# Shorter tail after the recurrence: both choices of the last half group placed by one scatter, routing and pair list moved earlier, gate and up products over four PSUM banks

A Trainium2 kernel in raw Bass, reviewed for correctness before it was run.

## The reference

~~~python
import numpy as np
import jax
import jax.numpy as jnp
def _softmax(x, axis=-1):
    return jax.nn.softmax(x, axis=axis)
def _gelu(x):
    return jax.nn.gelu(x, approximate=True)
def _silu(x):
    return jax.nn.silu(x)
def _sigmoid(x):
    return jax.nn.sigmoid(x)
def _layernorm(x, axis=-1, eps=1e-05):
    m = jnp.mean(x, axis=axis, keepdims=True)
    v = jnp.var(x, axis=axis, keepdims=True)
    return (x - m) / jnp.sqrt(v + eps)
def _scatter_add(tgt, idx, src, axis=0):
    return tgt.at[idx].add(src)
def _segment_sum(src, seg, n):
    return jax.ops.segment_sum(src, seg, n)
kernel_name = 'mk_adaln_ffn_d1_seqx_r4_4a0a41'
def setup_inputs(seed: int=0):
    np.random.seed(seed)
    _w = jnp.asarray
    def _rec_inputs():
        import jax
        import jax.numpy as jnp
        _rk = jax.random.key(seed)
        x = -7.109e-05 + 0.9999 * jax.random.normal(jax.random.fold_in(_rk, 1), (2, 1024, 256), jnp.float32)
        _lenS = 1024 - jax.random.randint(jax.random.fold_in(_rk, 7), (2,), 0, max(1, 1024 // 4) + 1, jnp.int32)
        _lenS2 = 1024 - jax.random.randint(jax.random.fold_in(_rk, 8), (2,), 0, max(1, 1024 // 4) + 1, jnp.int32)
        cond_1024 = 0.00191187 + 0.999416 * jax.random.normal(jax.random.fold_in(_rk, 11), (2, 256), jnp.float32)
        return (x, cond_1024)
    x, cond_1024 = _rec_inputs()
    def _L0_cond_setup():
        import jax, jax.numpy as jnp
        import numpy as np
        N, T, D, H = (64, 64, 256, 256)
        key = jax.random.key(seed)
        k1, k2, k3, k4 = jax.random.split(key, 4)
        x = jax.random.normal(k1, (N, T, D), dtype=jnp.float32)
        h0 = jax.random.normal(k2, (N, H), dtype=jnp.float32)
        Wx = jax.random.normal(k3, (D, H), dtype=jnp.float32) / jnp.sqrt(jnp.float32(D))
        Wh = jax.random.normal(k4, (H, H), dtype=jnp.float32) / jnp.sqrt(jnp.float32(H))
        b = jnp.zeros((H,), dtype=jnp.float32)
        return {'x': x, 'h0': h0, 'Wx': Wx, 'Wh': Wh, 'b': b}
    _L0_cond_all = _L0_cond_setup()
    _L0_cond_in = {k: v for k, v in _L0_cond_all.items() if k in ('Wx', 'Wh', 'b')}
    del _L0_cond_all
    def _L0_ffn_setup():
        import jax, jax.numpy as jnp
        import numpy as np
        B, S, H = (2, 512, 256)
        E, I, K = (8, 1024, 2)
        def _moe_forward(x, gate_w, wg, wu, wd):
            b, s, h = x.shape
            x_flat = x.reshape(-1, h)
            logits = x_flat @ gate_w.T
            top_v, top_i = jax.lax.top_k(logits, K)
            probs = jax.nn.softmax(top_v.astype(jnp.float32), axis=-1).astype(logits.dtype)
            one_hot = jax.nn.one_hot(top_i, E, dtype=probs.dtype)
            combine = jnp.einsum('tk,tke->et', probs, one_hot)
            def body(acc, ws):
                wge, wue, wde, we = ws
                hidden = jax.nn.silu(x_flat @ wge.T) * (x_flat @ wue.T)
                return (acc + we[:, None] * (hidden @ wde.T), None)
            out, _ = jax.lax.scan(body, jnp.zeros_like(x_flat), (wg, wu, wd, combine))
            return out.reshape(b, s, h)
        key = jax.random.key(seed)
        ks = jax.random.split(key, 5)
        scale_h = 1.0 / np.sqrt(H)
        scale_i = 1.0 / np.sqrt(I)
        x = jax.random.normal(ks[0], (B, S, H), dtype=jnp.float32)
        gate_w = jax.random.normal(ks[1], (E, H), dtype=jnp.float32) * scale_h
        wg = jax.random.normal(ks[2], (E, I, H), dtype=jnp.float32) * scale_h
        wu = jax.random.normal(ks[3], (E, I, H), dtype=jnp.float32) * scale_h
        wd = jax.random.normal(ks[4], (E, H, I), dtype=jnp.float32) * scale_i
        return {'x': x, 'gate_w': gate_w, 'wg': wg, 'wu': wu, 'wd': wd}
    _L0_ffn_all = _L0_ffn_setup()
    _L0_ffn_in = {k: v for k, v in _L0_ffn_all.items() if k in ('gate_w', 'wg', 'wu', 'wd')}
    del _L0_ffn_all
    return {'x': x, 'cond_1024': cond_1024, 'L0_cond_Wx': _L0_cond_in['Wx'], 'L0_cond_Wh': _L0_cond_in['Wh'], 'L0_cond_b': _L0_cond_in['b'], 'L0_ffn_gate_w': _L0_ffn_in['gate_w'], 'L0_ffn_wg': _L0_ffn_in['wg'], 'L0_ffn_wu': _L0_ffn_in['wu'], 'L0_ffn_wd': _L0_ffn_in['wd']}
def reference(x, cond_1024, L0_cond_Wx, L0_cond_Wh, L0_cond_b, L0_ffn_gate_w, L0_ffn_wg, L0_ffn_wu, L0_ffn_wd):
    import jax
    import jax.numpy as jnp
    def _L0_cond_ref(x, h0, Wx, Wh, b):
        import jax, jax.numpy as jnp
        import numpy as np
        N, T, D, H = (64, 64, 256, 256)
        xW = jnp.einsum('ntd,dh->nth', x, Wx) + b
        def step(prev_h, xw_t):
            next_h = jnp.tanh(xw_t + prev_h @ Wh)
            return (next_h, next_h)
        _, hs = jax.lax.scan(step, h0, jnp.swapaxes(xW, 0, 1))
        return jnp.swapaxes(hs, 0, 1)
    def _L0_ffn_ref(x, gate_w, wg, wu, wd):
        import jax, jax.numpy as jnp
        import numpy as np
        B, S, H = (2, 512, 256)
        E, I, K = (8, 1024, 2)
        def _moe_forward(x, gate_w, wg, wu, wd):
            b, s, h = x.shape
            x_flat = x.reshape(-1, h)
            logits = x_flat @ gate_w.T
            top_v, top_i = jax.lax.top_k(logits, K)
            probs = jax.nn.softmax(top_v.astype(jnp.float32), axis=-1).astype(logits.dtype)
            one_hot = jax.nn.one_hot(top_i, E, dtype=probs.dtype)
            combine = jnp.einsum('tk,tke->et', probs, one_hot)
            def body(acc, ws):
                wge, wue, wde, we = ws
                hidden = jax.nn.silu(x_flat @ wge.T) * (x_flat @ wue.T)
                return (acc + we[:, None] * (hidden @ wde.T), None)
            out, _ = jax.lax.scan(body, jnp.zeros_like(x_flat), (wg, wu, wd, combine))
            return out.reshape(b, s, h)
        return _moe_forward(x, gate_w, wg, wu, wd)
    x = x + _L0_ffn_ref(_L0_cond_ref(x, cond_1024, L0_cond_Wx, L0_cond_Wh, L0_cond_b), L0_ffn_gate_w, L0_ffn_wg, L0_ffn_wu, L0_ffn_wd)
    return x
_drawn_inputs = setup_inputs
def setup_inputs(seed=0):
    import zlib
    import numpy as np
    out = dict(_drawn_inputs(seed))
    spreads = {'L0_cond_b': (0.0, 0.1)}
    factors = {}
    for name, (base, spread) in spreads.items():
        noise = np.random.default_rng([zlib.crc32(name.encode()), seed]).standard_normal(out[name].shape)
        drawn = base * np.exp(spread * noise) if base else spread * noise
        out[name] = jnp.asarray(drawn.astype(out[name].dtype))
    for name, factor in factors.items():
        out[name] = (out[name] * factor).astype(out[name].dtype)
    return out
~~~

## The kernel before

This version passed the check below.

Parts that the change does not touch are left out, as marked.

~~~python
from contextlib import ExitStack
import concourse.bass as bass
from concourse import mybir
F32 = mybir.dt.float32
F16 = mybir.dt.float16
I32 = mybir.dt.int32
ALU = mybir.AluOpType
ACT = mybir.ActivationFunctionType
AX = mybir.AxisListType
P = 128
SCALE = 16.0
NEG = -3.0e38
PAD = 8
TURN_ROWS_AT = (3, 4)
TANH_AT, RANK_AT, X_HI_AT = 12, 14, 16
LEAD = 3
TICKS = 19
FIRST = 32
START, PERIOD, HALF_T = 208 + FIRST, 24, 12
R = 64
WIDE, WIDE_FIRST = 30, 6
FRONT_AT = range(FIRST + 25, FIRST + 121, 12)
UNITS, FIRST_UNITS, FIRST_STEPS = 14, 24, 6
SILU_AT, HI_AT = (2, 8), (5, 11)
MUL_AT, LO_AT = (4, 10), (6, 0)
YT_AT, WEIGH_AT, X_OUT_AT = 12, (15, 18), (21, 22)
Y_TURN_AT, X_TURN_AT = (13, 14), (19, 20)
SLICE_AT, TAKE_AT, SHIFT_AT, PASS_AT = (7, 8, 9, 11), 19, (13, 14), 15
ADD_AT, SCATTER_AT = (16, 22), (0, 6, 12)
EXTRA = 2
LAST_SCATTERS = (-6, -1)
def build(nc, xT, x, h0T, wx, wh, bias, gateT, w_all, tok0, out):
    B, T, D = x.shape
    H = wh.shape[0]
    E = gateT.shape[2]
    KC = H // P
    TOK = B * T
    STEPS = P // B
    N = T + FIRST
    NBLK = -(-N // STEPS)
    WCOL = w_all.shape[2]
    INNER = WCOL // (3 * KC)
    IC = INNER // P
    HC = IC // 2
    GU = KC * 2 * INNER
    QW = HC * R
    CHUNK = 512
    NCH = E * WCOL // CHUNK
    RING = 4
    REGION = TOK + P
    ROWP = H + PAD
    RT = 22
    NPAIR = (N - START) // PERIOD
    DYN = NPAIR + EXTRA
    J = E // 2
    W = 2 * TOK // R + J
    WL = W + 1
    BIG = 1.0e6
    SEEDS = -(-STEPS // 3) * 2 * B
# ... lines 60 to 62 left out
    rows_dram = nc.dram_tensor("expert_rows", (E * REGION, ROWP), F32, kind="Internal").ap()
# ... lines 64 to 72 left out
    def rows_at(blk):
        return [tt for tt in range(5, STEPS) if not busy_act(blk * STEPS + tt)][:4]
    def late(blk):
        return max(1, rows_at(blk)[3] + 1 - RANK_AT)
    def first(blk):
        return 0 if blk else FIRST
    def x_hi_at(blk):
        if blk == 0:
            return FIRST + 3
        copies = rows_at(blk)
        at = [tt for tt in range(X_HI_AT, STEPS) if tt not in copies and not busy_act(blk * STEPS + tt)][0]
        assert at + 2 + 36 <= STEPS - LEAD
        return at
    def scatter_steps(blk):
        n = blk * STEPS + TICKS + 1 + late(blk)
        if blk == NBLK - 1:
            return [max(n, N + k) for k in LAST_SCATTERS]
        return [m for m in range(n, n + 2 * PERIOD) if (m - START) % PERIOD in SCATTER_AT][:2]
    def count_step(blk):
        return scatter_steps(blk)[0] - 1 if blk == NBLK - 1 else scatter_steps(blk)[1] - 3
    def scattered(groups):
        return 32 * groups
    def halves(blk):
        return 1 if blk == 1 else 0 if blk == NBLK else None
    def slice_step(p):
        return START + (p - 1) * PERIOD + SLICE_AT[0]
    def counted(p):
        n = slice_step(p)
        return sum(count_step(blk) < n for blk in range(1, NBLK))
    with ExitStack() as ctx:
        def sb(name, shape, dt):
            return ctx.enter_context(nc.sbuf_tensor(name, shape, dt))
        def ps(name, shape, dt):
            return ctx.enter_context(nc.psum_tensor(name, shape, dt))
        def sem(name):
            return ctx.enter_context(nc.semaphore(name))
# ... lines 109 to 193 left out
        wx_sb = stage[:, 2, :].rearrange("p (k n) -> p k n", k=2)
        gate_sb = stage[:, 1, 0:2 * E].rearrange("p (k e) -> p k e", k=2)
        bank = [ps(f"bank{n}", [P, 512], F32) for n in range(8)]
        xw = bank[0:3]
        p_g, p_u = bank[3], bank[4]
        p_y = bank[5][:, 0:H]
        p_x = bank[5][:, 256:512].bitcast(F16)
        p_yT = bank[6]
        misc = bank[7]
        p_rows = misc[:, 0:H].bitcast(F16)
        p_lg = misc[:, 0:E]
        p_rank = misc[:, 256:256 + E]
        p_cnt = misc[:, 320:320 + E]
        s_wx = sem("wx_and_bias_in")
        s_wh = sem("wh_in")
        s_h0 = sem("h0_in")
        s_gate = sem("gate_and_tokens_in")
        s_x = sem("x_in")
        s_st = [sem(f"stage_in{n}") for n in range(RING)]
# ... lines 213 to 275 left out
        def two(first, second):
# ... lines 277 to 280 left out
            return bass.AP(first.tensor, first.offset, [list(rows), [step, 2], list(cols)])
        def fixed(v):
            return isinstance(v, int)
        def wide(p):
# ... lines 285 to 289 left out
        LISTED, ENDS = 13, 10
# ... lines 291 to 301 left out
        def _(sp):
# ... lines 303 to 306 left out
            sp.dma_start(gate_sb, gateT).then_inc(s_gate, 16)
            sp.dma_start(tok[:], tok0).then_inc(s_gate, 16)
            def load_x(blk):
                sp.wait_ge(s_xlo, blk)
                sp.dma_start(xt, xT[:, :, blk * P:(blk + 1) * P]).then_inc(s_x, 16)
            def load_chunk(c):
                if c >= RING:
                    sp.wait_ge(s_cl, 2 * (c - RING + 1))
                sp.dma_start(stage[:, c % RING], w_cols[:, c * CHUNK:(c + 1) * CHUNK]).then_inc(s_st[c % RING], 16)
            def load_pair(p, groups):
                sp.wait_ge(s_sc, scattered(groups))
                sp.wait_ge(s_row, p + 1 if fixed(p) else set_count)
                if not fixed(p) or p > 0:
                    sp.wait_ge(s_xtp, 2 * p if fixed(p) else turned_count)
                    sp.wait_ge(s_tk, 3 * p if fixed(p) else taken_count)
                for half in range(2):
                    row = sp.value_load(row_now[0:1, half:half + 1], min_val=0, max_val=E * REGION - R)
# ... lines 324 to 365 left out
        def _(pe):
# ... lines 367 to 375 left out
            def next_xw(blk, tt):
# ... lines 377 to 381 left out
                if 0 <= n < 36 // each:
                    for k in range(each):
                        mm = xw_mm(blk + 1, (blk * STEPS + tt + 2) % 3, n // 3 * each + k)
                    if n == 36 // each - 1:
                        mm.then_inc(s_xw, 1)
                    return each
                return 0
# ... lines 389 to 396 left out
            def ahead(n, ws):
                for w in ws:
                    for m in range(2):
                        for k in range(2):
                            mm = product(before(n, m), w, m, k, col(hi, n - 1, k))
                mm.then_inc(s_zh, 1)
            def state_products(n):
                leads = n + LEAD < N
# ... lines 405 to 407 left out
                for m in range(2):
                    for k in range(2):
# ... lines 410 to 415 left out
                        else:
                            mm = product(to, wh_hi, m, k, mv)
                mm.then_inc(s_pre, 1)
            def low_weights(n):
                for m in range(2):
                    for k in range(2):
                        mm = product(before(n, m), wh_lo, m, k, col(hi, n - 1, k))
                if seeds(n - 2):
                    mm.then_inc(s_zh, 1)
            def logits(i, g):
                if g > 0:
# ... lines 427 to 430 left out
                for k in range(2):
                    for hp, gp in ((hi, gate_hi), (hi, gate_lo), (lo, gate_hi)):
                        mm = pe.matmul(p_lg, hp[:, i, k, :], gp[:, k, :], start=(n == 0), stop=(n == 5))
                        n += 1
                mm.then_inc(s_lg, 1)
            def turn_rows(i, g, part):
                pe.wait_ge(s_rt, g * RT + 1)
                src = lo if part else hi
                for k in range(2):
                    c = part * H + k * P
                    mm = pe.transpose(p_rows[:, c:c + P], src[:, i, k, :], ident16[:])
                mm.then_inc(s_tr, 1)
            def ranks(i, g):
                pe.wait_ge(s_rows, g * 4 + 4)
                pe.wait_ge(s_rt, g * RT + 13)
                pe.matmul(p_rank, tri[:], chosen[:], start=True, stop=False)
                pe.matmul(p_rank, all1[:], seen[:, i, :], start=False, stop=True)
                pe.matmul(p_cnt, all1[:], seen[:, 1 - i, :], start=False, stop=True,
                          skip_group_check=True).then_inc(s_rk, 1)
            def route(i, g, tt):
                blk = g + 1
                if tt == 0:
                    logits(i, g)
# ... lines 454 to 461 left out
            def turn_x(p, part):
# ... lines 463 to 466 left out
                for c in range(KC * part, KC * part + KC):
                    mm = pe.transpose(p_x[:, c * P:(c + 1) * P], xrow16[:, c * P:(c + 1) * P], ident16[:])
                mm.then_inc(s_xtp, 1)
            def turn_y(p, m):
                if m == 0:
                    pe.wait_ge(s_yt, p + 1)
                    pe.wait_ge(s_xt, 2 * p + 4)
                mm = pe.transpose(p_y[:, m * P:(m + 1) * P], yT[:, m * P:(m + 1) * P], ident32[:])
                if m == 1:
                    mm.then_inc(s_yb, 1)
            def gate_up(p, half, e, up, g, n0, n1):
                q = 2 * p + half
                if n0 == 0:
                    if not up and g == 0 and half == 0:
                        pe.wait_ge(s_xt, 2 * p + 2)
                    if not fixed(q) or q or g:
                        pe.wait_ge(s_hid if up else s_sil, 2 * q + g)
                xs = x_Tb if fixed(p) and p % 2 else x_Ta
                dst = p_u if up else p_g
                cols, each = (P, HC // 2) if wide(p) else (R, HC)
                first = (2 * half + g) * each if wide(p) else g * each
                at = g * QW
                for n in range(n0, n1):
                    c, k = n // (3 * KC), n // 3 % KC
                    w, xpart = ((w_hi, k), (w_hi, KC + k), (w_lo, k))[n % 3]
                    col = k * 2 * INNER + up * INNER + (first + c) * P
                    mm = pe.matmul(dst[:, at + c * cols:at + (c + 1) * cols], w[:, e, col:col + P],
                                   xs[:, xpart, 0:P] if wide(p) else xs[:, xpart, half * R:(half + 1) * R],
                                   start=(n % (3 * KC) == 0), stop=(n % (3 * KC) == 3 * KC - 1), skip_group_check=True)
                if n1 == each * 3 * KC:
                    mm.then_inc(s_u if up else s_g, 1)
            def down(p, half, e, g, n0, n1):
                q = 2 * p + half
                if n0 == 0:
# ... lines 501 to 515 left out
                if n1 == each * 6:
                    mm.then_inc(s_d, 1)
            def keep_warm(dst, n):
                while n > 0:
                    pe.matmul(dst[:, 0:min(n, 4) * R], wh_hi[:, 0, 0:P], wh_hi_cols[:, 0:min(n, 4) * R],
# ... lines 521 to 571 left out
            for r in range(3):
                mm = pe.matmul(xw[r][:, 0:2 * P].rearrange("p (a c) -> p a c", a=2), all1[:],
                               all1[:].unsqueeze(1).to_broadcast([P, 2, P]), start=True, stop=True,
                               skip_group_check=True)
            mm.then_inc(s_bits, 1)
            for n in range(15):
                pe.matmul(bank[(3, 4, 6)[n % 3]][:].rearrange("p (a c) -> p a c", a=4), all1[:],
# ... lines 579 to 583 left out
            for r in range(3):
                for n in range(12):
                    mm = xw_mm(0, r, n)
            mm.then_inc(s_xw, 1)
            pe.wait_ge(s_whi, 2)
            pe.wait_ge(s_prep, 3)
# ... lines 590 to 592 left out
                ahead(n, (wh_hi, wh_lo) if n < FIRST + 2 else (wh_hi,))
            for n in range(FIRST, N):
                step(n // STEPS, n // STEPS % 2, n % STEPS)
            ALL = HC * 6
            def finish_pair(p, e):
                for g in range(2):
                    down(p, 1, e, g, 0, ALL)
            def both(p, half, e, g):
                for up in range(2):
                    gate_up(p, half, e, up, g, 0, ALL)
            def whole_pair(p, j, between=None):
                ea, eb = 2 * j, 2 * j + 1
                both(p, 0, ea, 0)
                for m in range(2):
                    turn_y(p - 1, m)
                both(p, 0, ea, 1)
                both(p, 1, eb, 0)
                if between is not None:
                    between()
                both(p, 1, eb, 1)
                for g in range(2):
                    down(p, 0, ea, g, 0, ALL)
                for part in range(2):
                    turn_x(p + 1, part)
                finish_pair(p, eb)
            g = NBLK - 1
            pe.wait_ge(s_next, made_before(N))
            logits(g % 2, g)
            finish_pair(NPAIR - 1, expert(NPAIR - 1, 1))
            for part in range(2):
                turn_rows(g % 2, g, part)
# ... lines 624 to 647 left out
        def _(act):
            def copy_rows(g, n):
                act.wait_ge(s_tr, g * 2 + 2)
                if n == 0 and g > 0:
                    act.wait_ge(s_sc, scattered(g))
                cols = slice((n % 2) * H, (n % 2 + 1) * H)
                act.copy(rows16[:, n // 2, cols], p_rows[:, cols]).then_inc(s_rows, 1)
            def tanh_weight(g):
                act.wait_ge(s_rt, g * RT + 10)
                act.activation(st[:, 6:7], st[:, 5:6], ACT.Tanh, scale=0.5 / SCALE).then_inc(s_tanh, 1)
            def x_out(p, part):
                act.wait_ge(s_xtp, 2 * p + 2)
                if not fixed(p):
                    act.wait_ge(s_u, 4 * p)
                elif p > 1:
                    act.wait_ge(s_u, 4 * p - 4)
                xs = x_Tb if fixed(p) and p < DYN and p % 2 else x_Ta
                act.copy(xs[:, KC * part:KC * (part + 1), :].rearrange("p c t -> p (c t)"),
                         p_x[:, KC * part * P:KC * (part + 1) * P]).then_inc(s_xt, 1)
            def silu(p, half, g):
                q = 2 * p + half
                act.wait_ge(s_g, 2 * q + g + 1)
                if not fixed(q) or q:
                    act.wait_ge(s_hlo, 2 * q + g - 1)
                act.activation(hid[:, g * QW:(g + 1) * QW], p_g[:, g * QW:(g + 1) * QW],
                               ACT.Silu, scale=1 / SCALE).then_inc(s_sil, 1)
            def hidden_hi(p, half, g):
                q = 2 * p + half
                act.wait_ge(s_hid, 2 * q + g + 1)
                if not fixed(q) or q > 1:
                    act.wait_ge(s_d, 2 * q + g - 3)
                act.copy(hT_hi[half][:, g * QW:(g + 1) * QW], hid[:, g * QW:(g + 1) * QW]).then_inc(s_hhi, 1)
            def copy_yT(p):
                act.wait_ge(s_d, 4 * p + 4)
                if not fixed(p) or p:
                    act.wait_ge(s_yb, p)
                act.copy(yT, p_yT[:, 0:2 * P]).then_inc(s_yt, 1)
# ... lines 685 to 692 left out
            def split(n):
                c, cols = n // 2, slice(n * CHUNK // 2, (n + 1) * CHUNK // 2)
                act.wait_ge(s_st[c % RING], 16 * (c // RING + 1))
                act.activation(w_hi_cols[:, cols], half_stage(n), ACT.Copy, scale=SCALE).then_inc(s_ch, 1)
            def hi_of(n, made):
                i, c = state_at(n)
                src = preact(n).rearrange("p (c b) -> p c b", c=2)
                act.activation(hi[:, i, :, c:c + B], src, ACT.Tanh, scale=1 / SCALE).then_inc(made, 1)
            def step(blk, i, tt):
                n = blk * STEPS + tt
# ... lines 703 to 705 left out
                act.wait_ge(s_pre, n - FIRST + 1)
                act.activation(h32_at(n), preact(n), ACT.Tanh, scale=1 / SCALE).then_inc(s_h32, 1)
                if n + LEAD < N:
                    hi_of(n + LEAD, s_next)
# ... lines 710 to 737 left out
            act.wait_ge(s_wx, 32)
            act.activation(wx_hi, wx_sb, ACT.Copy, scale=SCALE).then_inc(s_whi, 1)
            act.wait_ge(s_x, 16)
            act.copy(x_hi, xt).then_inc(s_xhi, 1)
            act.wait_ge(s_wh, 16)
            act.activation(wh_hi[:], wh_sb, ACT.Copy, scale=SCALE).then_inc(s_whi, 1)
            act.wait_ge(s_h0, 16)
            act.copy(hi[:, 0, :, R - B:R], h0[:]).then_inc(s_hi, 1)
            for n in range(FIRST, FIRST + LEAD):
                act.wait_ge(s_zh, n - FIRST + 1)
                hi_of(n, s_hi)
            for n in range(FIRST, N):
                step(n // STEPS, n // STEPS % 2, n % STEPS)
            def nothing(n):
                pass
            def whole_pair(p, between=nothing):
                silu(p, 0, 0)
                between(0)
                hidden_hi(p, 0, 0)
                silu(p, 0, 1)
                between(1)
                weigh(p - 1, 0)
                hidden_hi(p, 0, 1)
                silu(p, 1, 0)
                weigh(p - 1, 1)
                between(2)
                hidden_hi(p, 1, 0)
                silu(p, 1, 1)
                hidden_hi(p, 1, 1)
                for part in range(2):
                    x_out(p + 1, part)
                copy_yT(p)
            g = NBLK - 1
            def rows_and_weight(n):
                if n < 2:
                    copy_rows(g, 2 * n)
                    copy_rows(g, 2 * n + 1)
                else:
                    tanh_weight(g)
            copy_yT(NPAIR - 1)
            whole_pair(NPAIR, rows_and_weight)
            for p in range(NPAIR + 1, DYN):
                whole_pair(p)
            end = end_of_all(act)
            with act.Fori(DYN, end) as p:
                whole_pair(p)
            for half in range(2):
                weigh(end - 1, half)
        @block.vector
        def _(v):
            def present(g):
                return here[:, 0:1] if g == 0 else here[:, 1:2] if g == NBLK - 1 else None
            def route(i, g, tick):
                def done(k):
                    v.wait_ge(s_rt, g * RT + k)
                def op(o):
                    o.then_inc(s_rt, 1)
                if tick == 1:
                    v.wait_ge(s_lg, g + 1)
                    op(v.tensor_copy(lg[:], p_lg))
                if tick == 3:
                    done(1)
                    op(v.tensor_reduce(st[:, 0:1], lg[:], AX.X, ALU.max))
                if tick == 4:
                    done(2)
                    op(v.scalar_tensor_tensor(out=pick[:], in0=lg[:], scalar=st[:, 0:1], in1=rev[:],
                                              op0=ALU.is_equal, op1=ALU.mult))
                if tick == 5:
                    done(3)
                    op(v.tensor_reduce(st[:, 4:5], pick[:], AX.X, ALU.max))
# ... lines 808 to 841 left out
                if tick == 15:
                    v.wait_ge(s_rk, g + 1)
                    done(13)
                    op(v.tensor_tensor(rank[:], p_rank, base[:], ALU.add))
                if tick == 16:
                    done(14)
                    op(v.tensor_tensor_reduce(pick[:], oh1[:], rank[:], 1.0, 0.0, ALU.mult, ALU.add, st[:, 2:3]))
                if tick == 17:
                    done(15)
                    op(v.tensor_tensor_reduce(pick[:], oh2[:], rank[:], 1.0, 0.0, ALU.mult, ALU.add, st[:, 3:4]))
                    v.wait_ge(s_tanh, g + 1)
                    if g > 0:
                        v.wait_ge(s_sc, scattered(g))
                    op(v.tensor_scalar(meta[:, 0, 1:2], st[:, 6:7], 0.5 / SCALE, 0.5 / SCALE, ALU.mult, ALU.add))
                if tick == 18:
                    op(v.tensor_scalar(meta[:, 1, 1:2], st[:, 6:7], -0.5 / SCALE, 0.5 / SCALE, ALU.mult, ALU.add))
                    op(v.tensor_copy(meta[:, :, 0:1], tok[:].unsqueeze(1).to_broadcast([P, 2, 1])))
                if tick == 19:
                    done(19)
                    op(v.tensor_scalar(tok[:], tok[:], float(STEPS), None, ALU.add))
                    v.wait_ge(s_rows, g * 4 + 4)
                    part = st if halves(g + 1) is None else st[halves(g + 1) * R:(halves(g + 1) + 1) * R]
                    for k in range(2):
                        op(v.tensor_copy(slot[0:part.shape[0], k:k + 1], part[:, 2 + k:3 + k]))
            def count(g):
                v.wait_ge(s_rk, g + 1)
                v.tensor_tensor(have[:], p_cnt, base[:], ALU.add).then_inc(s_cnt, 1)
            def make_slice(p, k, es=None):
                if es is None:
                    es = slice(expert(p, 0), expert(p, 1) + 1)
                begin, limit = taken[:, es], have[:, es]
                if wide(p):
                    begin, limit = begin.to_broadcast([P, 2]), limit.to_broadcast([P, 2])
                if k == 0:
                    if not fixed(p) or p:
# ... lines 877 to 879 left out
                    if fixed(p):
                        v.wait_ge(s_cnt, NBLK if p == DYN else NBLK - 1 if p > NPAIR else counted(p))
                    v.scalar_tensor_tensor(out=upto2[:], in0=begin, scalar=float(P if wide(p) else R), in1=limit,
                                           op0=ALU.add, op1=ALU.min).then_inc(s_sl, 1)
                elif k == 1:
                    v.wait_ge(s_sl, 5 * p + 1)
                    if wide(p):
                        v.tensor_tensor(row_now[:], upto2[0:1, :], row_off[:], ALU.add).then_inc(s_row, 1)
                    else:
                        v.tensor_scalar(row_now[:], upto2[0:1, :], -float(R), None, ALU.add).then_inc(s_row, 1)
                    v.tensor_tensor(pos2[:], upto2[:], in_wide[:] if wide(p) else in_half[:], ALU.add).then_inc(s_sl, 1)
                elif k == 2:
                    v.wait_ge(s_sl, 5 * p + 2)
                    v.tensor_tensor(val2[:], pos2[:], begin, ALU.is_ge).then_inc(s_sl, 1)
                else:
                    v.wait_ge(s_sl, 5 * p + 3)
                    v.tensor_reduce(valid[:], val2[:], AX.X, ALU.add).then_inc(s_sl, 1)
                    v.tensor_copy(taken[:, es], upto2[:, 0:1] if wide(p) else upto2[:]).then_inc(s_sl, 1)
            def whole_slice(p, es=None):
# ... lines 899 to 903 left out
            def make_list(k):
                e3 = early[:, 0:J * J].rearrange("p (i j) -> p i j", i=J)
                if k == 0:
                    v.wait_ge(s_cnt, NBLK)
                    v.wait_ge(s_sl, 5 * DYN)
                    o = v.scalar_tensor_tensor(out=need[:], in0=have[:], scalar=float(R - 1), in1=taken[:],
# ... lines 910 to 926 left out
                elif k == 8:
                    o = v.scalar_tensor_tensor(out=ends2[:, 0:1], in0=ends[:, 1:2], scalar=8, in1=ends[:, 0:1],
                                               op0=ALU.logical_shift_left, op1=ALU.bitwise_or)
                elif k == 9:
                    o = v.scalar_tensor_tensor(out=ends2[:, 1:2], in0=ends[:, 2:3], scalar=16, in1=ends2[:, 0:1],
                                               op0=ALU.logical_shift_left, op1=ALU.bitwise_or)
                elif k == 10:
                    o = v.tensor_tensor(past[:], hcol[:].unsqueeze(2).to_broadcast([1, WL, J - 1]),
                                        upto[0:1, 0:J - 1].unsqueeze(1).to_broadcast([1, WL, J - 1]), ALU.is_ge)
                elif k == 11:
                    o = v.tensor_reduce(pair_at[:], past[:], AX.X, ALU.add)
                elif k == 12:
                    o = v.tensor_copy(which[:], pair_at[:])
                o.then_inc(s_ls, 1)
            def times_up(p, half, g):
                q = 2 * p + half
                v.wait_ge(s_sil, 2 * q + g + 1)
                v.wait_ge(s_u, 2 * q + g + 1)
                part = hid[:, g * QW:(g + 1) * QW]
                v.scalar_tensor_tensor(out=part, in0=p_u[:, g * QW:(g + 1) * QW], scalar=1 / SCALE, in1=part,
                                       op0=ALU.mult, op1=ALU.mult).then_inc(s_hid, 1)
            def hidden_lo(p, half, g):
                q = 2 * p + half
                v.wait_ge(s_hhi, 2 * q + g + 1)
                cols = slice(g * QW, (g + 1) * QW)
                v.tensor_tensor(hT_lo[half][:, cols], hid[:, cols], hT_hi[half][:, cols],
                                ALU.subtract).then_inc(s_hlo, 1)
            def take(p):
                v.wait_ge(s_xrow, 32 * (p + 1))
                v.tensor_scalar(off_row[:], xrow[:, H:H + 1], trash[:, 0:1], None, ALU.subtract).then_inc(s_tk, 1)
                if not fixed(p) or p:
                    v.wait_ge(s_mv, p)
                v.tensor_copy(meta_in[:, 1:2], xrow[:, H + 1:H + 2]).then_inc(s_tk, 1)
                v.wait_ge(s_tk, 3 * p + 1)
                v.wait_ge(s_sl, 5 * p + 4)
                v.scalar_tensor_tensor(out=meta_in[:, 0:1], in0=off_row[:], scalar=valid[:, 0:1], in1=trash[:],
                                       op0=ALU.mult, op1=ALU.add).then_inc(s_tk, 1)
            def pass_on(p):
                v.wait_ge(s_tk, 3 * p + 3)
# ... lines 966 to 981 left out
            def split(n):
                v.wait_ge(s_ch, n + 1)
                cols = slice(n * CHUNK // 2, (n + 1) * CHUNK // 2)
                v.scalar_tensor_tensor(out=w_lo_cols[:, cols], in0=half_stage(n), scalar=SCALE,
                                       in1=w_hi_cols[:, cols], op0=ALU.mult, op1=ALU.subtract).then_inc(s_cl, 1)
            def tile(p, o):
                half, w = divmod(o, HALF_T)
# ... lines 989 to 1039 left out
            v.tensor_scalar(seed, b_sb[:].unsqueeze(1).unsqueeze(3).to_broadcast([P, SEEDS // (2 * B), 2, B]),
                            SCALE, None, ALU.mult).then_inc(s_prep, 1)
            v.wait_ge(s_prep, 1)
            v.wait_ge(s_bits, 1)
# ... lines 1044 to 1046 left out
            v.scalar_tensor_tensor(out=wx_lo, in0=wx_sb, scalar=SCALE, in1=wx_hi,
                                   op0=ALU.mult, op1=ALU.subtract).then_inc(s_prep, 1)
            v.wait_ge(s_xhi, 1)
            v.tensor_tensor(x_lo, xt, x_hi, ALU.subtract).then_inc(s_xlo, 1)
            v.wait_ge(s_whi, 2)
            v.scalar_tensor_tensor(out=wh_lo[:], in0=wh_sb, scalar=SCALE, in1=wh_hi[:],
                                   op0=ALU.mult, op1=ALU.subtract).then_inc(s_prep, 1)
            v.wait_ge(s_hi, 1)
            v.tensor_tensor(lo[:, 0, :, R - B:R], h0[:], hi[:, 0, :, R - B:R], ALU.subtract).then_inc(s_next, 1)
            v.wait_ge(s_gate, 32)
            v.tensor_scalar(gate_hi[:], gate_sb, SCALE, None, ALU.mult).then_inc(s_prep, 1)
            v.wait_ge(s_prep, 4)
            v.scalar_tensor_tensor(out=gate_lo[:], in0=gate_sb, scalar=SCALE, in1=gate_hi[:],
                                   op0=ALU.mult, op1=ALU.subtract).then_inc(s_prep, 1)
            v.wait_ge(s_cp, 5)
            v.wait_ge(s_padc, 4)
            v.tensor_copy(in_half[0:R, 0:1], hrow[0:R, 0:1]).then_inc(s_c, 1)
            v.tensor_scalar(in_wide[0:R, 0:1], hrow[0:R, 0:1], -float(R), None, ALU.add).then_inc(s_c, 1)
            v.tensor_scalar(in_wide[R:P, 1:2], hrow[R:P, 0:1], -float(R), None, ALU.add).then_inc(s_c, 1)
            v.tensor_scalar(in_half[R:P, 1:2], hrow[R:P, 0:1], -float(R), None, ALU.add).then_inc(s_c, 1)
            v.tensor_copy(taken[:], base[:]).then_inc(s_c, 1)
            v.wait_ge(s_c, 7)
            for n in range(FIRST, N):
                step(n // STEPS, n // STEPS % 2, n % STEPS)
            def nothing(n):
                pass
            def whole_pair(p, jobs=nothing):
                times_up(p, 0, 0)
                shift(p - 1, 0)
                jobs(0)
                hidden_lo(p, 0, 0)
                jobs(1)
                times_up(p, 0, 1)
                jobs(2)
                hidden_lo(p, 0, 1)
                jobs(3)
                times_up(p, 1, 0)
                shift(p - 1, 1)
                pass_on(p)
                jobs(4)
                hidden_lo(p, 1, 0)
                times_up(p, 1, 1)
                jobs(5)
                hidden_lo(p, 1, 1)
                take(p + 1)
                jobs(6)
            def lists(k0, k1):
                for k in range(k0, k1):
                    make_list(k)
            g = NBLK - 1
            route(g % 2, g, 1)
            hidden_lo(NPAIR - 1, 1, 1)
            for tick in range(3, 14):
                route(g % 2, g, tick)
            def count_and_place(n):
                if n == 5:
                    count(g)
                    for tick in (15, 16, 17):
                        route(g % 2, g, tick)
                if n == 6:
                    route(g % 2, g, 18)
                    route(g % 2, g, 19)
                    lists(0, 1)
                    whole_slice(DYN, slice(0, 2))
            def list_pairs(n):
                if n >= 1:
                    lists((1, 2, 3, 4, 5, 9)[n - 1], (2, 3, 4, 5, 9, LISTED)[n - 1])
            whole_pair(NPAIR, count_and_place)
            whole_pair(NPAIR + 1, list_pairs)
            end = end_of_all(v)
            v.wait_ge(s_ls, LISTED)
            with v.Fori(DYN, end) as p:
                listed_slice(p + 1)
                whole_pair(p)
            for half in range(2):
                shift(end - 1, half)
        @block.gpsimd
        def _(pool):
            def iota(out, pattern, base_, mult=0):
                return pool.iota(out, pattern, base=base_, channel_multiplier=mult,
                                 allow_small_or_imprecise_dtypes=True)
# ... lines 1128 to 1140 left out
            pool.wait_ge(s_cp, 4)
            pool.tensor_copy(ident16[:], ident32[:]).then_inc(s_cp, 1)
            iota(hrow[:], [[0, 1]], -R, 1)
            iota(trash[:], [[0, 1]], TOK, 1).then_inc(s_padc, 1)
# ... lines 1145 to 1149 left out
            def pin_to(n):
                p, o = pair_of(n)
                half, w = divmod(o, HALF_T)
                chunk = split_of(n // STEPS, n % STEPS)
                if p >= 0 and w in HI_AT:
                    pool.wait_ge(s_hhi, 2 * (2 * p + half) + HI_AT.index(w) + 1)
                elif chunk is not None:
                    pool.wait_ge(s_ch, chunk + 1)
                else:
                    pool.wait_ge(s_h32, n - FIRST)
            def scatter_rows(blk, k, at=None):
                half = halves(blk)
                rows_in = rows[:, k, :] if half is None else rows[half * R:(half + 1) * R, k, :]
                if at is not None:
                    pin_to(at - 1)
                pool.wait_ge(s_rt, RT * blk)
                pool.indirect_dma_start(rows_dram, bass.IndirectOffsetOnAxis(ap=slot[0:rows_in.shape[0], k:k + 1], axis=0),
                                        rows_in, None).then_inc(s_sc, 16)
            def add_half(p, half, weighed, added, s=s_scat):
                if fixed(weighed):
                    pool.wait_ge(s_y, weighed)
                    pool.wait_ge(s_acc, 32)
# ... lines 1172 to 1176 left out
                pool.indirect_dma_start(out, bass.IndirectOffsetOnAxis(ap=place_now[:, half:half + 1], axis=0),
                                        y_sb[part, :], None, compute_op=ALU.add).then_inc(s, 16)
            def add_static(p, half):
                if not wide(p):
                    add_half(p, half, parts(p) + half + 1, 16 * parts(p) + 16 * half)
                elif half == 0:
# ... lines 1183 to 1185 left out
                    pool.indirect_dma_start(out, bass.IndirectOffsetOnAxis(ap=place_wide[:, 0:1], axis=0),
                                            y_sb[:], None, compute_op=ALU.add).then_inc(s_scat, 16)
            for n in range(FIRST, N):
                blk, tt = divmod(n, STEPS)
                p, o = pair_of(n)
                if blk and n in scatter_steps(blk):
                    scatter_rows(blk, scatter_steps(blk).index(n), n)
                if p >= 1 and o in ADD_AT:
                    add_static(p - 1, ADD_AT.index(o))
            add_static(NPAIR - 1, 0)
            for k in range(2):
                scatter_rows(NBLK, k)
            add_static(NPAIR - 1, 1)
            for p in range(NPAIR, DYN - 1):
                for half in range(2):
                    add_static(p, half)
            end = end_of_all(pool)
            weighed = pool.alloc_register("weighed_count")
            added = pool.alloc_register("added_count")
            pool.reg_mov(weighed, parts(DYN - 1) + 1)
            pool.reg_mov(added, 16 * parts(DYN - 1))
# ... lines 1207 to 1215 left out
def kernel(x, cond_1024, L0_cond_Wx, L0_cond_Wh, L0_cond_b, L0_ffn_gate_w, L0_ffn_wg, L0_ffn_wu, L0_ffn_wd):
# ... lines 1217 to 1242 left out
    args = [nc.dram_tensor(k, v.shape, mybir.dt.from_np(v.dtype), kind="ExternalInput").ap() for k, v in arrays.items()]
    out = nc.dram_tensor("out", (b * t + P, d), F32, kind="ExternalOutput").ap()
# ... lines 1245 to 1248 left out
~~~

## The change

The last routing group holds only 64 tokens. The change places its first-choice rows on partitions 0 to 63 and its second-choice rows on partitions 64 to 127, so one 128-row scatter and two row copies replace two scatters and four copies. Ranks, count and row placement move to the front of pair `NPAIR`, and the whole list of remaining pairs is now made within that pair. After the recurrence the banks of `xw` are free, so the second half of the gate and up products goes to `bank[0]` and `bank[1]`, and TensorE can run one product ahead of the readers.

~~~diff
--- before.py
+++ after.py
@@ -90,11 +90,11 @@
         return [m for m in range(n, n + 2 * PERIOD) if (m - START) % PERIOD in SCATTER_AT][:2]
     def count_step(blk):
         return scatter_steps(blk)[0] - 1 if blk == NBLK - 1 else scatter_steps(blk)[1] - 3
     def scattered(groups):
-        return 32 * groups
-    def halves(blk):
-        return 1 if blk == 1 else 0 if blk == NBLK else None
+        return 32 * groups - 16 * (groups == NBLK)
+    def rows_made(g):
+        return 4 * g + (2 if g == NBLK - 1 else 4)
     def slice_step(p):
         return START + (p - 1) * PERIOD + SLICE_AT[0]
     def counted(p):
         n = slice_step(p)
@@ -199,8 +199,12 @@
         p_y = bank[5][:, 0:H]
         p_x = bank[5][:, 256:512].bitcast(F16)
         p_yT = bank[6]
         misc = bank[7]
+        def product_bank(up, g, late):
+            if late and g:
+                return bank[up]
+            return p_u if up else p_g
         p_rows = misc[:, 0:H].bitcast(F16)
         p_lg = misc[:, 0:E]
         p_rank = misc[:, 256:256 + E]
         p_cnt = misc[:, 320:320 + E]
@@ -437,12 +441,16 @@
                 pe.wait_ge(s_rt, g * RT + 1)
                 src = lo if part else hi
                 for k in range(2):
                     c = part * H + k * P
-                    mm = pe.transpose(p_rows[:, c:c + P], src[:, i, k, :], ident16[:])
+                    if g < NBLK - 1:
+                        mm = pe.transpose(p_rows[:, c:c + P], src[:, i, k, :], ident16[:])
+                        continue
+                    for half in range(2):
+                        mm = pe.transpose(p_rows[half * R:(half + 1) * R, c:c + P], src[:, i, k, 0:R], ident16[:])
                 mm.then_inc(s_tr, 1)
             def ranks(i, g):
-                pe.wait_ge(s_rows, g * 4 + 4)
+                pe.wait_ge(s_rows, rows_made(g))
                 pe.wait_ge(s_rt, g * RT + 13)
                 pe.matmul(p_rank, tri[:], chosen[:], start=True, stop=False)
                 pe.matmul(p_rank, all1[:], seen[:, i, :], start=False, stop=True)
                 pe.matmul(p_cnt, all1[:], seen[:, 1 - i, :], start=False, stop=True,
@@ -473,17 +481,19 @@
                     pe.wait_ge(s_xt, 2 * p + 4)
                 mm = pe.transpose(p_y[:, m * P:(m + 1) * P], yT[:, m * P:(m + 1) * P], ident32[:])
                 if m == 1:
                     mm.then_inc(s_yb, 1)
-            def gate_up(p, half, e, up, g, n0, n1):
+            def gate_up(p, half, e, up, g, n0, n1, late=False):
                 q = 2 * p + half
                 if n0 == 0:
                     if not up and g == 0 and half == 0:
                         pe.wait_ge(s_xt, 2 * p + 2)
-                    if not fixed(q) or q or g:
+                    if late and not (fixed(q) and q == 2 * NPAIR):
+                        pe.wait_ge(s_hid if up else s_sil, 2 * q + g - 1)
+                    elif q or g:
                         pe.wait_ge(s_hid if up else s_sil, 2 * q + g)
                 xs = x_Tb if fixed(p) and p % 2 else x_Ta
-                dst = p_u if up else p_g
+                dst = product_bank(up, g, late)
                 cols, each = (P, HC // 2) if wide(p) else (R, HC)
                 first = (2 * half + g) * each if wide(p) else g * each
                 at = g * QW
                 for n in range(n0, n1):
@@ -598,18 +608,18 @@
                 for g in range(2):
                     down(p, 1, e, g, 0, ALL)
             def both(p, half, e, g):
                 for up in range(2):
-                    gate_up(p, half, e, up, g, 0, ALL)
+                    gate_up(p, half, e, up, g, 0, ALL, True)
             def whole_pair(p, j, between=None):
                 ea, eb = 2 * j, 2 * j + 1
                 both(p, 0, ea, 0)
                 for m in range(2):
                     turn_y(p - 1, m)
+                if between is not None:
+                    between()
                 both(p, 0, ea, 1)
                 both(p, 1, eb, 0)
-                if between is not None:
-                    between()
                 both(p, 1, eb, 1)
                 for g in range(2):
                     down(p, 0, ea, g, 0, ALL)
                 for part in range(2):
@@ -663,14 +673,14 @@
                     act.wait_ge(s_u, 4 * p - 4)
                 xs = x_Tb if fixed(p) and p < DYN and p % 2 else x_Ta
                 act.copy(xs[:, KC * part:KC * (part + 1), :].rearrange("p c t -> p (c t)"),
                          p_x[:, KC * part * P:KC * (part + 1) * P]).then_inc(s_xt, 1)
-            def silu(p, half, g):
+            def silu(p, half, g, late=False):
                 q = 2 * p + half
                 act.wait_ge(s_g, 2 * q + g + 1)
                 if not fixed(q) or q:
                     act.wait_ge(s_hlo, 2 * q + g - 1)
-                act.activation(hid[:, g * QW:(g + 1) * QW], p_g[:, g * QW:(g + 1) * QW],
+                act.activation(hid[:, g * QW:(g + 1) * QW], product_bank(0, g, late)[:, g * QW:(g + 1) * QW],
                                ACT.Silu, scale=1 / SCALE).then_inc(s_sil, 1)
             def hidden_hi(p, half, g):
                 q = 2 * p + half
                 act.wait_ge(s_hid, 2 * q + g + 1)
@@ -750,30 +760,29 @@
                 step(n // STEPS, n // STEPS % 2, n % STEPS)
             def nothing(n):
                 pass
             def whole_pair(p, between=nothing):
-                silu(p, 0, 0)
+                silu(p, 0, 0, True)
                 between(0)
                 hidden_hi(p, 0, 0)
-                silu(p, 0, 1)
+                silu(p, 0, 1, True)
                 between(1)
                 weigh(p - 1, 0)
                 hidden_hi(p, 0, 1)
-                silu(p, 1, 0)
+                silu(p, 1, 0, True)
                 weigh(p - 1, 1)
                 between(2)
                 hidden_hi(p, 1, 0)
-                silu(p, 1, 1)
+                silu(p, 1, 1, True)
                 hidden_hi(p, 1, 1)
                 for part in range(2):
                     x_out(p + 1, part)
                 copy_yT(p)
             g = NBLK - 1
             def rows_and_weight(n):
-                if n < 2:
-                    copy_rows(g, 2 * n)
-                    copy_rows(g, 2 * n + 1)
-                else:
+                if n == 0:
+                    copy_rows(g, 0)
+                    copy_rows(g, 1)
                     tanh_weight(g)
             copy_yT(NPAIR - 1)
             whole_pair(NPAIR, rows_and_weight)
             for p in range(NPAIR + 1, DYN):
@@ -791,8 +800,9 @@
                 def done(k):
                     v.wait_ge(s_rt, g * RT + k)
                 def op(o):
                     o.then_inc(s_rt, 1)
+                last = g == NBLK - 1
                 if tick == 1:
                     v.wait_ge(s_lg, g + 1)
                     op(v.tensor_copy(lg[:], p_lg))
                 if tick == 3:
@@ -851,17 +861,27 @@
                     op(v.tensor_tensor_reduce(pick[:], oh2[:], rank[:], 1.0, 0.0, ALU.mult, ALU.add, st[:, 3:4]))
                     v.wait_ge(s_tanh, g + 1)
                     if g > 0:
                         v.wait_ge(s_sc, scattered(g))
-                    op(v.tensor_scalar(meta[:, 0, 1:2], st[:, 6:7], 0.5 / SCALE, 0.5 / SCALE, ALU.mult, ALU.add))
+                    to = meta[0:R, 0, 1:2] if last else meta[:, 0, 1:2]
+                    op(v.tensor_scalar(to, st[0:to.shape[0], 6:7], 0.5 / SCALE, 0.5 / SCALE, ALU.mult, ALU.add))
                 if tick == 18:
-                    op(v.tensor_scalar(meta[:, 1, 1:2], st[:, 6:7], -0.5 / SCALE, 0.5 / SCALE, ALU.mult, ALU.add))
-                    op(v.tensor_copy(meta[:, :, 0:1], tok[:].unsqueeze(1).to_broadcast([P, 2, 1])))
-                if tick == 19:
+                    to = meta[R:P, 0, 1:2] if last else meta[:, 1, 1:2]
+                    op(v.tensor_scalar(to, st[0:to.shape[0], 6:7], -0.5 / SCALE, 0.5 / SCALE, ALU.mult, ALU.add))
+                    if last:
+                        for half in range(2):
+                            op(v.tensor_copy(meta[half * R:(half + 1) * R, 0, 0:1], tok[0:R]))
+                    else:
+                        op(v.tensor_copy(meta[:, :, 0:1], tok[:].unsqueeze(1).to_broadcast([P, 2, 1])))
+                if tick == 19 and last:
+                    v.wait_ge(s_rows, rows_made(g))
+                    for half in range(2):
+                        op(v.tensor_copy(slot[half * R:(half + 1) * R, 0:1], st[0:R, 2 + half:3 + half]))
+                elif tick == 19:
                     done(19)
                     op(v.tensor_scalar(tok[:], tok[:], float(STEPS), None, ALU.add))
-                    v.wait_ge(s_rows, g * 4 + 4)
-                    part = st if halves(g + 1) is None else st[halves(g + 1) * R:(halves(g + 1) + 1) * R]
+                    v.wait_ge(s_rows, rows_made(g))
+                    part = st[R:P] if g == 0 else st
                     for k in range(2):
                         op(v.tensor_copy(slot[0:part.shape[0], k:k + 1], part[:, 2 + k:3 + k]))
             def count(g):
                 v.wait_ge(s_rk, g + 1)
@@ -937,14 +957,15 @@
                     o = v.tensor_reduce(pair_at[:], past[:], AX.X, ALU.add)
                 elif k == 12:
                     o = v.tensor_copy(which[:], pair_at[:])
                 o.then_inc(s_ls, 1)
-            def times_up(p, half, g):
+            def times_up(p, half, g, late=False):
                 q = 2 * p + half
                 v.wait_ge(s_sil, 2 * q + g + 1)
                 v.wait_ge(s_u, 2 * q + g + 1)
                 part = hid[:, g * QW:(g + 1) * QW]
-                v.scalar_tensor_tensor(out=part, in0=p_u[:, g * QW:(g + 1) * QW], scalar=1 / SCALE, in1=part,
+                v.scalar_tensor_tensor(out=part, in0=product_bank(1, g, late)[:, g * QW:(g + 1) * QW],
+                                       scalar=1 / SCALE, in1=part,
                                        op0=ALU.mult, op1=ALU.mult).then_inc(s_hid, 1)
             def hidden_lo(p, half, g):
                 q = 2 * p + half
                 v.wait_ge(s_hhi, 2 * q + g + 1)
@@ -1070,23 +1091,23 @@
                 step(n // STEPS, n // STEPS % 2, n % STEPS)
             def nothing(n):
                 pass
             def whole_pair(p, jobs=nothing):
-                times_up(p, 0, 0)
+                times_up(p, 0, 0, True)
                 shift(p - 1, 0)
                 jobs(0)
                 hidden_lo(p, 0, 0)
                 jobs(1)
-                times_up(p, 0, 1)
+                times_up(p, 0, 1, True)
                 jobs(2)
                 hidden_lo(p, 0, 1)
                 jobs(3)
-                times_up(p, 1, 0)
+                times_up(p, 1, 0, True)
                 shift(p - 1, 1)
                 pass_on(p)
                 jobs(4)
                 hidden_lo(p, 1, 0)
-                times_up(p, 1, 1)
+                times_up(p, 1, 1, True)
                 jobs(5)
                 hidden_lo(p, 1, 1)
                 take(p + 1)
                 jobs(6)
@@ -1098,22 +1119,21 @@
             hidden_lo(NPAIR - 1, 1, 1)
             for tick in range(3, 14):
                 route(g % 2, g, tick)
             def count_and_place(n):
-                if n == 5:
+                if n == 0:
                     count(g)
                     for tick in (15, 16, 17):
                         route(g % 2, g, tick)
-                if n == 6:
+                if n == 1:
                     route(g % 2, g, 18)
                     route(g % 2, g, 19)
-                    lists(0, 1)
+                if 2 <= n < 6:
+                    lists((0, 4, 7, 10)[n - 2], (4, 7, 10, LISTED)[n - 2])
+                if n == 6:
                     whole_slice(DYN, slice(0, 2))
-            def list_pairs(n):
-                if n >= 1:
-                    lists((1, 2, 3, 4, 5, 9)[n - 1], (2, 3, 4, 5, 9, LISTED)[n - 1])
             whole_pair(NPAIR, count_and_place)
-            whole_pair(NPAIR + 1, list_pairs)
+            whole_pair(NPAIR + 1)
             end = end_of_all(v)
             v.wait_ge(s_ls, LISTED)
             with v.Fori(DYN, end) as p:
                 listed_slice(p + 1)
@@ -1157,10 +1177,9 @@
                     pool.wait_ge(s_ch, chunk + 1)
                 else:
                     pool.wait_ge(s_h32, n - FIRST)
             def scatter_rows(blk, k, at=None):
-                half = halves(blk)
-                rows_in = rows[:, k, :] if half is None else rows[half * R:(half + 1) * R, k, :]
+                rows_in = rows[R:P, k, :] if blk == 1 else rows[:, k, :]
                 if at is not None:
                     pin_to(at - 1)
                 pool.wait_ge(s_rt, RT * blk)
                 pool.indirect_dma_start(rows_dram, bass.IndirectOffsetOnAxis(ap=slot[0:rows_in.shape[0], k:k + 1], axis=0),
@@ -1192,10 +1211,9 @@
                     scatter_rows(blk, scatter_steps(blk).index(n), n)
                 if p >= 1 and o in ADD_AT:
                     add_static(p - 1, ADD_AT.index(o))
             add_static(NPAIR - 1, 0)
-            for k in range(2):
-                scatter_rows(NBLK, k)
+            scatter_rows(NBLK, 0)
             add_static(NPAIR - 1, 1)
             for p in range(NPAIR, DYN - 1):
                 for half in range(2):
                     add_static(p, half)
~~~

## The check

The check is the build for the chip, then a run in the instruction-level simulator with its race detector on. The run must end, and the outputs must be finite and agree with the reference within bounds. The ways it can end:

A. it passes
B. a data race: two accesses to the same memory (SBUF, PSUM or DRAM) that nothing orders, a PSUM bank conflict among them
C. a semaphore race: a wait that different increments can meet, or an increment or clear that is not ordered with a wait and can change what the wait sees
D. deadlock or hang: instructions wait on each other for ever, whether the build finds the cycle, the simulator stops, or the run times out
E. NaN or inf turns up in an output or on the way
F. wrong values: finite, but they differ from the reference by more than the check allows
G. a read of memory that was never written or still holds another tile's data, or an access out of bounds
H. the build refuses the kernel: no space, an operand or instruction that the hardware rules do not allow, or a check of the builder such as low-precision accumulation
I. the chip stops the program with an error

## The review, before the run

Numbers used: NBLK = 17, last group g = 16, NPAIR = 34, DYN = 36, RT = 22, R = 64.

**Scatter count.** Sixteen groups give 32 each and the last gives 16, which is 528. `scattered(17)` = 544 - 16 = 528. Waits with g ≤ 16 are unchanged. Safe.

**Row copies.** `rows_made(16)` = 66, and ScalarE makes 64 + 2. Both `ranks` and tick 19 use it. `copy_rows(g, 0)` still waits for the older scatters, 512. Safe.

**s_rt count.** Ticks 15 to 17 bring the total to 17. Tick 18 now gives three operations (18, 19, 20) and tick 19 gives two (21, 22). `scatter_rows` waits for 22 * 17. Safe.

**Layout.** The last tokens are columns 0 to 63 of block slot 0. Each transpose reads `src[:, i, k, 0:R]` and writes 64 PSUM partitions starting at 0 or 64, which are legal column tiles. Weights, token numbers and slots for partitions 64 to 127 come from `st[0:R]` and `tok[0:R]`. A token's two experts differ, so the 128 slots are unique.

**Product banks.** For m = 2q + g, product m shares its bank with m - 2. The waits `s_sil` and `s_hid` ≥ m - 1 mean that m - 2 has been read. At q = 68 the old full waits remain (136, then 137), which covers the change of scheme. PE waited for `made_before(N)` on `s_next` before the last logits, so the `preact` reads in banks 0 and 1 are over. `silu` and `times_up` choose the same bank through `late`. Safe, assuming elided code writes no seed or warm-up to these banks late.

**Deadlock.** VectorE now blocks in `jobs(0)` on `s_rk`. PE reaches `ranks` after `both(p, 0, ea, 0)` and `turn_y`, and needs 66 row copies and 13 route operations. ScalarE makes the copies right after `silu(p, 0, 0)`, and VectorE did the 13 operations before the pair. No cycle found.

**List.** Step 0 waits for `s_cnt` 17 and `s_sl` 180. `count(g)` now runs at n = 0. Slice 35 must already be done, since `take(35)` needs it and no job in this pair makes it. The list still reads `taken` before `whole_slice(DYN, ...)` changes it.

**Same-engine order in tick 19: least trust.** Tick 17 writes `st[:, 3:4]` with the second `tensor_tensor_reduce`, operation 16. The old tick 19 began with `done(19)`, so operation 16 had completed before `slot` was copied. The new branch `if tick == 19 and last:` has only `v.wait_ge(s_rows, rows_made(g))` before it reads `st[0:R, 2 + half:3 + half]`.

Column 2 is operation 15 and is covered by `done(15)` in tick 17. Column 3 is operation 16, and no later wait covers it. VectorE's waits in between are these:
- `s_tanh` depends on operation 10.
- `s_sc` ≥ 512 depends on older scatters.
- `s_hhi` in `hidden_lo(p, 0, 0)` depends on `times_up`, issued earlier.
- `s_rows` depends on the transposes.

None of them follows operation 16. Several VectorE operations lie between, so the value would probably be right. The Trainium skill's VectorE page says, however, that the drain between VectorE operations does not make a same-engine read after write safe without a semaphore.

The kernel itself follows that rule at long distance. `count` and `make_slice` are both on VectorE, yet the latter waits on `s_cnt`. `take` waits on `s_sl` for `valid`. A detector that orders accesses by semaphores would report the write and the read of `st[0:64, 3]`.

A pass remains possible if the detector accepts program order across intervening operations.

A 0.27, B 0.57, C 0.03, D 0.04, E 0.01, F 0.03, G 0.02, H 0.03, I 0.00.

Forecast: B

## The result

The version failed with a data race.

~~~text
RaceCondition: Single-core race (core 0)
READ(st) without proper synchronization with prior op WRITE(st) which is DVE instruction #2424, but this READ is only synchronized with DVE instructions through #2423.
Prior Instruction I-30912 : DVE TENSOR_TENSOR_REDUCE wait:S[routed]>=367 out=[dt.float32@pick_set:[[8, 128], [1, 8]], dt.float32@st_set+3:[[8, 128], [1, 1]]] in=[dt.float32@oh2_set:[[8, 128], [1, 8]], dt.float32@rank_set:[[8, 128], [1, 8]], 0, 1] isa_opcode=174 verify=True op_name=TENSOR_TENSOR_REDUCE rd1_en=True subdim=0 shape=CustomDveShape.TTSS imm2=0.0 row=1 perf_max=0 stateful=False 
Current Instruction I-30923 : DVE TensorCopy out=[dt.int32@slot_set+128:[[2, 64], [1, 1]]] in=[dt.float32@st_set+3:[[8, 64], [1, 1]]]  update:S[routed]++1
~~~

## The repair

A later version passed the same check. Against the failing version:

~~~diff
--- before.py
+++ after.py
@@ -867,18 +867,19 @@
                 if tick == 18:
                     to = meta[R:P, 0, 1:2] if last else meta[:, 1, 1:2]
                     op(v.tensor_scalar(to, st[0:to.shape[0], 6:7], -0.5 / SCALE, 0.5 / SCALE, ALU.mult, ALU.add))
                     if last:
                         for half in range(2):
                             op(v.tensor_copy(meta[half * R:(half + 1) * R, 0, 0:1], tok[0:R]))
                     else:
                         op(v.tensor_copy(meta[:, :, 0:1], tok[:].unsqueeze(1).to_broadcast([P, 2, 1])))
                 if tick == 19 and last:
+                    done(16)
                     v.wait_ge(s_rows, rows_made(g))
                     for half in range(2):
                         op(v.tensor_copy(slot[half * R:(half + 1) * R, 0:1], st[0:R, 2 + half:3 + half]))
                 elif tick == 19:
                     done(19)
                     op(v.tensor_scalar(tok[:], tok[:], float(STEPS), None, ALU.add))
                     v.wait_ge(s_rows, rows_made(g))
                     part = st[R:P] if g == 0 else st
                     for k in range(2):
~~~

## Why

The last group is g = 16 (NBLK = 17) and RT = 22. Its waits on the semaphore `s_rt`, printed as `S[routed]` in the message, therefore start from 16 * 22 = 352.

**The write.** Tick 17 first does `done(15)`, which waits for 352 + 15 = 367. It then issues the reduction over `oh2` and `rank` that writes `st[:, 3:4]`. This matches the prior instruction in the message: a TENSOR_TENSOR_REDUCE with `wait:S[routed]>=367`, inputs `oh2_set` and `rank_set`, and output `st_set+3`. It is routing operation 16 of the group, and its completion brings `s_rt` to 368.

**The read.** In tick 19 the new branch copies `st[0:R, 2 + half:3 + half]` into `slot[half * R:(half + 1) * R, 0:1]`. For half = 1 the source is column 3 on partitions 0 to 63 and the destination starts at partition 64. The message shows this copy: 64 partitions from `st_set+3` to `slot_set+128`, where a row step of 2 puts offset 128 at partition 64.

**What lies between.** VectorE takes these waits after it issues operation 16:
- `s_tanh` follows operation 10.
- `s_sc` at 512 follows older scatters.
- `s_hhi` in `hidden_lo(p, 0, 0)` follows `times_up(p, 0, 0, True)`, issued before the jobs.
- `s_rows` at 66 follows the transposes and the ScalarE copies.

None of them depends on operation 16. The newest routing operation that VectorE has waited for is number 15. That fits the message's limit, "only synchronized with DVE instructions through #2423", one short of the writer, #2424.

The first copy, half = 0, reads column 2. Operation 15 wrote it in tick 16, and `done(15)` covers it, which fits the report naming column 3.

**How the change lost the order.** The old tick 19 began with `done(19)`. Its immediate use was the update of `tok`, which overwrites what operation 19 read. A wait for count 19 also covered operation 16, so it protected the slot copies as well. The new branch does not update `tok` and has no such wait, so the second protection went with the first.

**The repair.** The only changed line is `done(16)` at the head of the last-group branch. It waits for `s_rt` at 368, which operation 16 reaches when it completes. The copy of column 3 then follows the write of column 3. This is a real wait on the producer's completion and not a way around the detector. A wait for 19 is not needed here, because the copies read nothing that operations 17 to 20 write.

The line after it, `v.wait_ge(s_rows, rows_made(g))`, is unchanged and has nothing to do with the fault. The product banks, the halved scatter, the transposes into partition halves and the earlier list are unchanged between the failing and the passing version, so they did not cause this failure.

The evidence does not settle whether the copy would have read a stale value. The detector reports missing order, and the failing version's outputs are not shown.

## On a chip

Stale values are possible in principle, since the Trainium skill's VectorE page reports that consecutive VectorE operations can read stale data without a semaphore. The same page reports that one intervening VectorE operation removed the effect, and the code puts several between the write and the copy, so harm looks unlikely, though no chip run of this kernel is shown. If the copy did read an old rank, it would send a second-choice row to a wrong slot.

## The review in hindsight

The review named the right lines and the right letter. The deciding step was to treat each column of `st` separately: "Column 2 is operation 15 and is covered by `done(15)` in tick 17. Column 3 is operation 16, and no later wait covers it." It then listed the remaining VectorE waits and traced each to its source, which closed the chance that another engine's semaphore carried the order.

Comparing the old branch with the new one exposed the loss: `done(19)` had served both `tok` and the slot copies. Two details of the message, the wait at 367 and the output at `st_set+3`, agree with that account.

One point was incomplete. The review cited the skill page for same-engine reads without a semaphore, and judged that the value would probably be right because of the operations between. It did not say that, in the cases the same page measured, one intervening operation removed the stale read, which is the actual support for that judgement. This does not affect the forecast, since program order with other operations between did not satisfy the detector here.

## What to carry to other kernels

When a branch is split and a wait is left out of the new copy, list every later read that the wait covered, not only the operation next to it. Where one compute engine makes every increment and completes its operations in order, a wait on a running count also covers the earlier operations in the count; DMAs in flight that share a semaphore give no such order. For each read on the same engine, find the exact count at which its producer completes and a wait that reaches it; program order with other operations between did not satisfy the race detector here. Check each column or slice separately, because neighbours may come from different operations.
